# A change to a kernel

A Trainium2 kernel in raw Bass for eight cores. Each change is traced through the code before it is run; then its result is given, and at the end why.

## The inputs

From the reference program:

~~~python
kernel_name = 'mk_xattn_seq_d2_seqx_r8_72f5ce'
~~~

The reference program's inputs, by name, type and shape, before any split over the cores:

~~~text
x: float32 [64, 128, 160]
ctx_768: float32 [64, 120, 96]
L0_xattn_n1_g: float32 [160]
L0_xattn_n1_b: float32 [160]
L0_xattn_q1: float32 [160, 160]
L0_xattn_k1: float32 [160, 160]
L0_xattn_v1: float32 [160, 160]
L0_xattn_o1_w: float32 [160, 160]
L0_xattn_o1_b: float32 [160]
L0_xattn_n2_g: float32 [160]
L0_xattn_n2_b: float32 [160]
L0_xattn_q2: float32 [160, 160]
L0_xattn_k2: float32 [96, 160]
L0_xattn_v2: float32 [96, 160]
L0_xattn_o2_w: float32 [160, 160]
L0_xattn_o2_b: float32 [160]
L0_xattn_n3_g: float32 [160]
L0_xattn_n3_b: float32 [160]
L0_xattn_ff_w1: float32 [160, 1280]
L0_xattn_ff_b1: float32 [1280]
L0_xattn_ff_w2: float32 [640, 160]
L0_xattn_ff_b2: float32 [160]
L1_xattn_Wq: float32 [160, 160]
L1_xattn_Wk: float32 [96, 160]
L1_xattn_Wv: float32 [96, 160]
L1_xattn_Wq_ca: float32 [4, 160]
L1_xattn_Wk_ca: float32 [96, 160]
L1_xattn_Wv_ca: float32 [96, 160]
L1_xattn_Wout: float32 [160, 160]
L1_xattn_b_out: float32 [160]
~~~

## The kernel

This version passes the check below. Parts that the changes do not touch are left out, as marked.

~~~python
import concourse.bass as bass
from concourse import mybir
from contextlib import ExitStack
F32 = mybir.dt.float32
F32R = mybir.dt.float32r
ALU = mybir.AluOpType
ACT = mybir.ActivationFunctionType
AX = mybir.AxisListType
CORES = 8
B, N, D = 64 // CORES, 128, 160
NC_, C = 120, 96
H, DH = 20, 8
D0, D1 = 128, 32
GROUPS = H // 4
# ... lines 15 to 17 left out
HL, DL = 8, 20
CA = 4
NE = NC_ - CA
LA, LB = 80, 80
J = 2 * B
# ... lines 23 to 30 left out
def split_stack(ap, slots):
    v = ap.rearrange("p (n k d) -> p n k d", k=4, d=DH)
    return v[:, :, slots, :]
class Pack:
    def __init__(self, nc, ctx, name, pieces, cuts=()):
# ... lines 36 to 39 left out
        self.sb = ctx.enter_context(nc.sbuf_tensor(f"{name}_sb", [128, self.width], F32))
    def load(self, queue, d, chunk=0):
        cols = slice(self.bounds[chunk], self.bounds[chunk + 1])
        queue.dma_start(self.sb[:, cols], d[self.name][:, cols]).then_inc(self.loaded[chunk], 16)
    def wait(self, eng, a=0, b=None):
        for loaded in self.loaded[a:b]:
            eng.wait_ge(loaded, 16)
    def piece(self, name, rows=128):
        at = 0
        for n, cols in self.pieces:
# ... lines 50 to 57 stand in the diff
SELF_CUT = (2 * 3 * D,)
FF_CUTS, LAST_CUTS = (640, 1280, 1920, 2560), (480, 960, 1440)
class Memory:
    def __init__(self, nc, ctx):
        def sb(name, shape, dt=F32):
            return ctx.enter_context(nc.sbuf_tensor(name, shape, dt))
        def sem(name):
            return ctx.enter_context(nc.semaphore(name))
        self.X, self.XG = sb("X", [N, B, D]), sb("XG", [N, B, D])
        self.MV, self.rstd = sb("MV", [N, B, 2]), sb("rstd", [N, B])
        self.veps, self.eps, self.half = sb("veps", [N, B]), sb("eps", [N, 1]), sb("half", [N, 1])
        self.table, self.zero, self.zero_ready = sb("table", [N, 1]), sb("zero", [N, 1]), sem("zero_ready")
# ... lines 70 to 76 stand in the diff
        self.cross_w = Pack(nc, ctx, "cross_pack", CROSS_PIECES)
        self.ff_w = Pack(nc, ctx, "ff_pack", FF_PIECES, FF_CUTS)
        self.last_w = Pack(nc, ctx, "last_pack", LAST_PIECES, LAST_CUTS)
        self.norm1_loaded, self.vectors_loaded, self.ctx_loaded = (
            sem(n) for n in ("norm1_loaded", "vectors_loaded", "ctx_loaded"))
# ... lines 82 to 84 left out
    def inverse_deviation(self, pool, a, b, nth):
        shape = [N, b - a]
        pool.tensor_tensor(self.veps[:, a:b].unsqueeze(2), self.MV[:, a:b, 1:2],
                           self.eps[:, :].unsqueeze(2).broadcast_to(shape + [1]), ALU.add).then_inc(self.rstd_step, 1)
        pool.wait_ge(self.rstd_step, 2 * nth + 1)
        pool.tensor_tensor(self.rstd[:, a:b], self.veps[:, a:b], self.half[:, :].broadcast_to(shape), ALU.pow)\
# ... lines 91 to 93 left out
    def centre(self, dve, j, ln):
        dve.scalar_tensor_tensor(self.XG[:, j, :], self.X[:, j, :], self.MV[:, j, 0:1], self.LN[:, ln, :],
                                 op0=ALU.subtract, op1=ALU.mult).then_inc(self.centred, 1)
def setup(nc, ctx, M, d):
    sem = lambda n: ctx.enter_context(nc.semaphore(n))
# ... lines 99 to 106 left out
    def sync(sp):
        load_x(sp, 0)
        load_vectors(sp, 0, 2, M.norm1_loaded)
        M.self_w.load(sp, d, 0)
        load_x(sp, 1)
        load_x(sp, 2)
# ... lines 113 to 119 stand in the diff
        pool.memset(M.ident[:, :], 0.0).then_inc(zeroed, 1)
        pool.memset(M.half[:, :], -0.5).then_inc(zeroed, 1)
        pool.memset(M.eps[:, :], EPS).then_inc(zeroed, 1)
        pool.wait_ge(zeroed, 3)
        pool.affine_select(out=M.ident[:, :], in_=M.ident[:, :], compare_op=ALU.not_equal, fill=1.0, base=0,
# ... lines 125 to 150 left out
class Norm:
    def __init__(self, nc, ctx, M, tag):
        def sb(name, shape, dt=F32):
            return ctx.enter_context(nc.sbuf_tensor(f"{name}_{tag}", shape, dt))
        self.M = M
        self.h, self.hs = sb("h", [N, 2, D]), sb("hs", [N, 2, 4, D1], F32R)
# ... lines 157 to 159 left out
    def scale(self, dve, k, nth, j, ln):
        u, M = k % 2, self.M
# ... lines 162 to 165 left out
        dve.scalar_tensor_tensor(self.h[:, u, :], M.XG[:, j, :], M.rstd[:, j:j + 1], M.LN[:, ln + 1, :],
                                 op0=ALU.mult, op1=ALU.add).then_inc(self.h_ready, 1)
    def split_tail(self, pool, k):
# ... lines 169 to 171 left out
        tail = self.h[:, u, D0:D].unsqueeze(1).broadcast_to([N, 2, D1])
        pool.tensor_copy(hs[:, 0::2, :], tail).then_inc(self.step, 1)
        pool.wait_ge(self.step, NORM_STEPS * k + 1)
        high = hs[:, 0:1, :].bitcast(F32).broadcast_to([N, 2, D1])
        pool.tensor_tensor(hs[:, 1::2, :], tail, high, ALU.subtract).then_inc(self.step, 1)
def stack_weight(eng, raw, out, done, base):
    eng.tensor_copy(out, raw).then_inc(done, 1)
    eng.wait_ge(done, base + 1)
    eng.tensor_tensor(out[64:128], raw[64:128], out[64:128].bitcast(F32), ALU.subtract).then_inc(done, 1)
# ... lines 181 to 183 left out
        def sb(name, shape):
            return ctx.enter_context(nc.sbuf_tensor(f"{name}_a", shape, F32R))
        self.turned = sb("turned", [128, T_BUFS, 2 * GROUPS, N])
        self.kB, self.qB = sb("kB", [128, 2, GROUPS, 4, N]), sb("qB", [128, 2, GROUPS, 4, N])
def attention(nc, ctx, M, blocks):
    def sb(name, shape, dt=F32):
        return ctx.enter_context(nc.sbuf_tensor(f"{name}_a", shape, dt))
    def sem(name):
        return ctx.enter_context(nc.semaphore(f"{name}_a"))
    weights = (M.self_w, M.cross_w)
# ... lines 194 to 196 left out
    qs, ks = sb("qs", [N, H * 32], F32R), sb("ks", [N, H * 32], F32R)
    V_BUFS, RING = 5, 12
    negmax, parts = sb("negmax", [N, 2, H]), sb("parts", [N, 2, H], F32R)
    mT = sb("mT", [2 * H, 2, N])
# ... lines 201 to 207 stand in the diff
        sem(n) for n in ("hT_ready", "qkv_done", "high_ready", "v_copied", "low_ready", "v_ready"))
    turned, turned_copied, s_done, s_reduced = (sem(n) for n in ("turned", "turned_copied", "s_done", "s_reduced"))
    kB_loaded, qB_loaded = [sem("kB_loaded0"), sem("kB_loaded1")], [sem("qB_loaded0"), sem("qB_loaded1")]
# ... lines 211 to 213 left out
    num_copied, num_turned, rec_ready, a_ready, a_turned, aT_ready = (
        sem(n) for n in ("num_copied", "num_turned", "rec_ready", "a_ready", "a_turned", "aT_ready"))
    o_done, x_ready, bias_added = sem("o_done"), sem("x_ready"), sem("bias_added")
    S, T, PV, OUT, TURN, TURN2 = M.ps[0:2], M.ps[2:4], M.ps[4], M.ps[5], M.ps[6], M.ps[7]
    QKV = [OUT, T[0], T[1], PV] + [OUT] * (J - 4)
    num, num_turned_ps = PV[:, 0:256], PV[:, 256:512]
    scale = DH ** -0.5
# ... lines 221 to 223 left out
    def keys(j):
        return NC_ if j >= B else N
# ... lines 226 to 229 left out
    def stages(order, first, last):
        def at(step, j, *which):
            if 0 <= j < J:
                step(j, *which)
        for i in range(first, last):
            order(i, at)
    def sync(sp, weights_at):
        def key_blocks(j):
# ... lines 238 to 242 left out
            for r in range(4):
                rows = slice(32 * r, 32 * r + 32)
                sp.dma_start(blocks.kB[rows, j % 2, :, r, :].bitcast(F32),
                             blocks.turned[rows, j % T_BUFS, 5:10, :].bitcast(F32)).then_inc(kB_loaded[j % 2], 16)
        def query_blocks(j):
# ... lines 248 to 252 left out
            for r in range(4):
                rows = slice(32 * r, 32 * r + 32)
                sp.dma_start(blocks.qB[rows, j % 2, :, r, :].bitcast(F32),
                             blocks.turned[rows, j % T_BUFS, 0:5, :].bitcast(F32)).then_inc(qB_loaded[j % 2], 16)
        def maxima(j):
            sp.wait_ge(mT_ready, j + 1)
            sp.wait_ge(qB_loaded[j % 2], loads(j, Q_LOADS))
            for s in range(2):
                to = blocks.qB[24 + s:25 + s, j % 2, :, :, :].rearrange("p g r n -> p (g r) n").bitcast(F32)
                sp.dma_start(to, mT[H * s:H * s + H, j % 2, :]).then_inc(max_loaded[j % 2], 16)
# ... lines 263 to 268 left out
    def gpsimd(pool, rstd_at_start, midway):
# ... lines 270 to 280 left out
        def place_v(j):
# ... lines 282 to 287 left out
            nk = keys(j)
            src = v[0:nk, j % V_BUFS, :].rearrange("p (n e) -> p n e", e=DH)
            to = bass.AP(vpad, u * H * 32, [[2 * H * 32, nk], [4 * 32 + DH, 3], [32, 4], [1, DH]])
# ... lines 291 to 296 stand in the diff
            pool.wait_ge(M.centred, j + 1)
            x = M.X[:, j % B, :]
            pool.tensor_tensor(x, x, M.BIAS[:, j // B, :], ALU.add).then_inc(bias_added, 1)
        def split_max(j):
# ... lines 301 to 305 left out
            pool.tensor_tensor(parts[:, 1, :], negmax[:, j % 2, :], parts[:, 0, :].bitcast(F32), ALU.subtract)\
# ... lines 307 to 322 left out
        def order(i, at):
            at(split_max, i)
# ... lines 325 to 331 stand in the diff
            if i >= -1:
                at(split_tail, i + LOOKAHEAD + 1)
        stages(order, FIRST, LAST)
    def scalar(act, midway):
        def blank_keys(u):
            act.wait_ge(M.zero_ready, 1)
            for g in range(GROUPS):
                last = act.activation(blocks.kB[:, u, g, :, :], M.zero[:, :].unsqueeze(2).broadcast_to([128, 4, N]), ACT.Copy)
            last.then_inc(kB_blank, 1)
        def high_halves(j):
# ... lines 342 to 347 left out
            q4 = QKV[j][:, 0:D].rearrange("p (n d) -> p n d", d=DH).unsqueeze(2).broadcast_to([N, H, 2, DH])
            k4 = QKV[j][0:nk, D:2 * D].rearrange("p (n d) -> p n d", d=DH).unsqueeze(2).broadcast_to([nk, H, 2, DH])
            act.activation(split_stack(qs[:, :], slice(0, 3, 2)), q4, ACT.Copy).then_inc(high_ready, 1)
            act.activation(split_stack(ks[0:nk, :], slice(0, 2)), k4, ACT.Copy).then_inc(high_ready, 1)
            act.activation(v[0:nk, j % V_BUFS, :], QKV[j][0:nk, 2 * D:3 * D], ACT.Copy).then_inc(v_copied, 1)
        def copy_turned(j, part):
# ... lines 354 to 357 left out
            bank = (TURN, S[j] if j < 2 else TURN, TURN2)[part]
            act.activation(blocks.turned[:, j % T_BUFS, a:b, :], bank[:, 0:128 * (b - a)].rearrange("p (g n) -> p g n", n=N),
                           ACT.Copy).then_inc(turned_copied, 1)
# ... lines 361 to 366 left out
        def copy_num(j):
# ... lines 368 to 370 left out
            act.activation(numS[:, :], num, ACT.Copy).then_inc(num_copied, 1)
        def copy_aT(j):
# ... lines 373 to 379 stand in the diff
            at(exps, i - 1, 1)
            at(copy_turned, i + 3, 0)
# ... lines 382 to 387 left out
            at(exps, i - 1, 4)
            midway(i, 0)
# ... lines 390 to 395 stand in the diff
            norm.scale(dve, j, j, j % B, 2 * (j // B))
        def split_weights(cross):
            W, done = weights[cross], w_split[cross]
            W.wait(dve, 0, 1)
            stack_weight(dve, W.piece("wq_raw"), wqs[cross][:, :], done, 0)
# ... lines 401 to 406 left out
        def low_halves(j):
# ... lines 408 to 412 left out
            q = QKV[j][:, 0:D].rearrange("p (n d) -> p n d", d=DH).unsqueeze(2)
            k = QKV[j][0:nk, D:2 * D].rearrange("p (n d) -> p n d", d=DH).unsqueeze(2)
            dve.tensor_tensor(split_stack(qs[:, :], slice(1, 2)), q, split_stack(qs[:, :], slice(0, 1)).bitcast(F32),
                              ALU.subtract).then_inc(low_ready, 1)
            dve.tensor_tensor(split_stack(ks[0:nk, :], slice(2, 3)), k, split_stack(ks[0:nk, :], slice(0, 1)).bitcast(F32),
                              ALU.subtract).then_inc(low_ready, 1)
# ... lines 419 to 425 left out
        def copy_max(j):
# ... lines 427 to 429 left out
            dve.tensor_copy(mT[:, j % 2, :], TURN2[0:2 * H, 0:N]).then_inc(mT_ready, 1)
        def divide(j):
            dve.wait_ge(num_turned, j + 1)
            by_head = num_turned_ps.rearrange("p (h c) -> p h c", c=32)
            dve.reciprocal(rec[:, :, :], by_head[:, :, 24:27]).then_inc(rec_ready, 1)
# ... lines 435 to 443 stand in the diff
            x = M.X[:, j % B, :]
            dve.tensor_tensor(x, OUT[:, 0:D], x, ALU.add).then_inc(x_ready, 1)
# ... lines 446 to 483 left out
    def tensor(pe, before_max, midway):
        def turn_h(j):
# ... lines 486 to 494 left out
            pe.transpose(TURN2[:, 256:384], norm.h[:, u, 0:D0], M.ident[:, :])
            pe.transpose(TURN2[:, 384:512], norm.hs[:, u].rearrange("p k d -> p (k d)").bitcast(F32), M.ident[:, :])\
              .then_inc(norm.h_used, 1)
        def project(j):
            cross = j // B
            W, nq = weights[cross], (1 if cross else 3) * D
            if j % B == 0:
                pe.wait_ge(w_split[cross], 2)
                W.wait(pe, 0, 1)
# ... lines 504 to 507 left out
                pe.wait_ge(x_ready, j - 6)
            pe.matmul(QKV[j][:, 0:nq], hT[:, :], W.piece("wq0"), start=True, stop=False)
# ... lines 510 to 516 stand in the diff
            if part == 0:
# ... lines 518 to 524 stand in the diff
            elif j < 2:
                pe.wait_ge(hT_ready, 2 * (j + 3))
            elif j + 1 < J:
# ... lines 528 to 531 left out
            bank = (TURN, S[j] if j < 2 else TURN, TURN2)[part]
            for n in range(a, b):
                src, g = (qs, n) if n < GROUPS else (ks, n - GROUPS)
                last = pe.transpose(bank[:, 128 * (n - a):128 * (n - a) + 128], src[:, 128 * g:128 * g + 128].bitcast(F32),
                                    M.ident[:, :])
# ... lines 537 to 546 left out
        def turn_max(j):
# ... lines 548 to 550 left out
            pe.transpose(TURN2[0:2 * H, 0:N], parts[:, :, :].rearrange("p s n -> p (s n)").bitcast(F32), M.ident[:, :])\
# ... lines 552 to 559 left out
                      blocks.qB[:, j % 2, g, :, :].rearrange("p r n -> p (r n)"), start=True, stop=True).then_inc(t_done, 1)
        def weighted(j, g):
            pe.wait_ge(p_ready, 5 * j + g + 1)
# ... lines 563 to 569 stand in the diff
                                 pT[0:nk, (5 * j + g) % RING, 128 * r:128 * r + 128], start=(g == 0), stop=(g in (2, 4)),
                                 skip_group_check=True)
            last.then_inc(pv_done, 1)
        def turn_num(j):
            pe.wait_ge(num_copied, j + 1)
# ... lines 575 to 598 stand in the diff
            at(scores_turned, i - 1, 1)
            at(weighted, i - 2, 4)
            midway(pe, i, 0)
# ... lines 602 to 656 left out
def fold_keys(nc, ctx, M, attn):
    def sb(name, shape):
        return ctx.enter_context(nc.sbuf_tensor(f"{name}_k", shape, F32))
    sem = lambda n: ctx.enter_context(nc.semaphore(n))
    W = M.last_w
# ... lines 662 to 664 left out
    ca32 = sb("ca32", [C, B, HL, CA])
# ... lines 666 to 668 left out
    k2_done, k2_ready, k2b_ready, folded, wk2_ready = (
        sem(n) for n in ("k2_done", "k2_ready", "k2b_ready", "folded", "wk2_ready"))
    BANK, VALUES = M.ps[6], M.ps[4]
# ... lines 672 to 678 stand in the diff
        pe.wait_ge(ca32_ready, 1)
        pe.wait_ge(attn.x_ready, J)
        for t in range(2):
            last = pe.matmul(VALUES[0:LA, 256 * t:256 * t + 256], W.piece("wvca", C)[:, LA * t:LA * t + LA],
                             ca32[:, :, :, :].rearrange("p b n t -> p (b n t)"), start=True, stop=True)
        last.then_inc(v2_done, 1)
    def vector_values(dve):
        W.wait(dve)
        dve.wait_ge(v2_done, 1)
        shape = [LA, 2, B, HL * CA]
        mask = W.piece("vmask", LA).rearrange("p (t n) -> p t n", t=2)
        dve.tensor_tensor(v2T[:, :, :, :], VALUES[0:LA, :].rearrange("p (t b n) -> p t b n", t=2, b=B),
                          mask.unsqueeze(2).broadcast_to(shape), ALU.mult).then_inc(v2_ready, 1)
    def tensor_values_out(pe):
        pe.wait_ge(v2_ready, 1)
        pe.wait_ge(wk2_ready, 1)
        wout = W.piece("wout", LA).rearrange("p (t n) -> p t n", t=2)
# ... lines 696 to 700 left out
    def scalar_values_out(act):
        act.wait_ge(v2w_done, 1)
        act.activation(v2w[:, :, :], BANK[:, 0:2 * D].rearrange("p (g n) -> p g n", g=B // 4), ACT.Copy)\
           .then_inc(v2w_ready, 1)
    def tensor_keys(pe):
        W.wait(pe)
# ... lines 707 to 713 stand in the diff
        for s, (r0, r1, _) in enumerate(parts):
            last = act.activation(k2[0:r1 - r0, s, :], BANK[0:r1 - r0, B * CA * s:B * CA * s + B * CA], ACT.Copy)
        last.then_inc(k2_ready, 1)
    def gpsimd(pool):
        W.wait(pool)
        pool.wait_ge(k2_ready, 1)
        for s, (r0, r1, n) in enumerate(parts):
            shape = [r1 - r0, B, HL, CA]
            mask = W.piece("kmask_" + n, r1 - r0).rearrange("p (n t) -> p n t", t=CA)
            pool.tensor_tensor(k2b[0:r1 - r0, s, :].rearrange("p (b n t) -> p b n t", b=B, t=CA),
                               k2[0:r1 - r0, s, :].rearrange("p (b t) -> p b t", t=CA).unsqueeze(2).broadcast_to(shape),
                               mask.unsqueeze(1).broadcast_to(shape), ALU.mult).then_inc(k2b_ready, 1)
    def tensor_fold(pe):
        pe.wait_ge(k2b_ready, 2)
        for t in range(2):
            for s, (r0, r1, n) in enumerate(parts):
                last = pe.matmul(BANK[0:LA, 256 * t:256 * t + 256], W.piece("wqT_" + n, r1 - r0)[:, LA * t:LA * t + LA],
                                 k2b[0:r1 - r0, s, :], start=(s == 0), stop=(s == 1))
        last.then_inc(folded, 1)
    def scalar_fold(act):
        act.wait_ge(folded, 1)
        for t in range(2):
            last = act.activation(wk2[:, :, 32 * t:32 * t + 32],
                                  BANK[0:LA, 256 * t:256 * t + 256].rearrange("p (b n) -> p b n", b=B), ACT.Copy)
# ... lines 738 to 744 left out
def feed_forward(nc, ctx, M, attn, fold):
    G, Q, PARTS = B // 4, 4, 8
    def sb(name, shape, dt=F32):
        return ctx.enter_context(nc.sbuf_tensor(f"{name}_f", shape, dt))
    def sem(name):
        return ctx.enter_context(nc.semaphore(f"{name}_f"))
    W = M.ff_w
    w1, w1_raw, b1 = W.piece("w1"), W.piece("w1_raw"), W.piece("b1")
    w2 = W.piece("w2").rearrange("p (t n) -> p t n", t=FT)
# ... lines 754 to 760 left out
        sem(n) for n in ("up_done", "gate_ready", "f_ready", "down_done", "x_ready"))
    A, GP, DOWN = (M.ps[1], M.ps[3]), (M.ps[0], M.ps[2]), M.ps[4:6]
    TR = M.ps[7]
    def split_weights(pool, part):
        cols = slice(2 * FF // PARTS * part, 2 * FF // PARTS * (part + 1))
        W.wait(pool)
        stack_weight(pool, w1_raw[:, cols], w1s[:, cols], w_split, 4 * part)
# ... lines 768 to 770 left out
        pool.tensor_tensor(w1_low[:, cols], w1[:, cols], w1_high[:, cols].bitcast(F32), ALU.subtract).then_inc(w_split, 1)
# ... lines 772 to 777 left out
    def copy_hT(act, k, u, q):
# ... lines 779 to 781 left out
        act.activation(hT[:, u, N * q:N * q + N], TR[:, 0:128], ACT.Copy).then_inc(hT_ready, 1)
        act.activation(hsT[:, u, N * q:N * q + N], TR[:, 128:256], ACT.Copy).then_inc(hT_ready, 1)
    def low_part(dve, k, q):
        cols = slice(N * q, N * q + N)
# ... lines 786 to 788 left out
        dve.tensor_tensor(hT_low[k % 2][:, cols], TR[:, 0:128], hT[:, k % 2, cols].bitcast(F32), ALU.subtract)\
           .then_inc(low_ready, 1)
    def gelu(act, k, t):
        u = k % 2
        if k == 0 and t == 0:
            W.wait(act)
# ... lines 795 to 799 left out
    def gated(dve, k, u, t):
        dve.wait_ge(gate_ready, FT * k + t + 1)
        if k == 0:
            dve.wait_ge(attn.pv_done, attn.RING * 6 + t + 1)
            if t == 0:
                W.wait(dve)
        if t == 0 and k >= 2:
            dve.wait_ge(down_done, Q * (k - 1))
        dve.scalar_tensor_tensor(f[:, u, t, :], A[(u + t) % 2][:, :], b1[:, t:t + 1], gate[:, (u + t) % 2, :],
                                 ALU.add, ALU.mult).then_inc(f_ready, 1)
# ... lines 810 to 817 left out
    def turn_h(pe, j):
# ... lines 819 to 824 left out
        pe.transpose(TR[:, 0:128], norm.h[:, j % 2, 0:D0], M.ident[:, :])
        pe.transpose(TR[:, 128:256], norm.hs[:, j % 2].rearrange("p k d -> p (k d)").bitcast(F32), M.ident[:, :])\
          .then_inc(norm.h_used, 1)
    def up_tile(pe, k, t):
# ... lines 829 to 839 left out
        for bank, at in ((GP, FF), (A, 0)):
            out, cols = bank[(u + t) % 2][:, :], slice(at + 128 * t, at + 128 * t + 128)
# ... lines 842 to 863 left out
def second_block(nc, ctx, M, d, out, attn, ffn, fold):
    def sb(name, shape, dt=F32):
        return ctx.enter_context(nc.sbuf_tensor(f"{name}_l", shape, dt))
    def sem(name):
# ... lines 868 to 874 stand in the diff
    RING, V_BUFS, K_BUFS = 6, 4, 3
    qs, ks, k1s = sb("qs", [N, HL, SLOT], F32R), sb("ks", [NE, HL, SLOT], F32R), sb("k1s", [N, 128], F32R)
    qd, kd = sb("qd", [128, 2, PAIRS, N], F32R), sb("kd", [128, K_BUFS, PAIRS, NE], F32R)
    k1d = sb("k1d", [CAR, K_BUFS, N], F32R)
    qB, kB = sb("qB", [128, 2, PAIRS, 2, N], F32R), sb("kB", [128, 2, PAIRS, 2, N], F32R)
    k1B, caB = sb("k1B", [CAK, HL, N], F32R), sb("caB", [CAR, 2, HL, C], F32R)
    cad = sb("cad", [CAK, B, C], F32R)
    pT = sb("pT", [128, RING, 512])
    ca_raw = pT[0:CAK, 0:2, :].rearrange("p u n -> p (u n)")[:, 0:B * C].rearrange("p (b n) -> p b n", b=B)
    vpad, xpad = sb("vpad", [NE, V_BUFS, HL, 32]), sb("xpad", [N, 2, HL, 32])
    negmax, parts, mT = sb("negmax", [N, 2, 2 * HL]), sb("parts", [N, 2, 2 * HL], F32R), sb("mT", [4 * HL, 2, N])
    numS, num1S = sb("numS", [128, 2 * N]), sb("num1S", [128, 2 * C])
    rec, rec1 = sb("rec", [N, HL]), sb("rec1", [C, HL])
    hs, hs1 = sb("hs", [N, D]), sb("hs1", [C, D])
    hsT, hs1T = sb("hsT", [LA, 2, 2 * N]), sb("hs1T", [LA, 2 * C])
    xT = sb("xT", [LA, 2 * N])
    p2, sum2, max2 = sb("p2", [C, 3, 32]), sb("sum2", [C, 2, HL]), sb("max2", [C, HL])
# ... lines 892 to 894 left out
        sem(n) for n in ("spare_zeroed", "qB_blank", "kB_blank", "pads_zeroed"))
    x_turned, xT_ready, projected, high_ready, v_copied, low_ready = (
        sem(n) for n in ("x_turned", "xT_ready", "projected", "high_ready", "v_copied", "low_ready"))
# ... lines 898 to 901 left out
        sem(n) for n in ("s_done", "s_reduced", "parts_ready", "max_turned", "mT_ready"))
    t_done, p_ready, pv_done = sem("t_done"), sem("p_ready"), sem("pv_done")
    num_copied, num_turned, rec_ready, hs_ready, hs_turned, hsT_ready = (
        sem(n) for n in ("num_copied", "num_turned", "rec_ready", "hs_ready", "hs_turned", "hsT_ready"))
    num1_copied, num1_turned, rec1_ready, hs1_ready, hs1_turned, hs1T_ready = (
        sem(n) for n in ("num1_copied", "num1_turned", "rec1_ready", "hs1_ready", "hs1_turned", "hs1T_ready"))
    xpad_copied, bias_added = sem("xpad_copied"), sem("bias_added")
    s2_done, max2_ready, e2_ready, sum2_ready, p2_ready, p2_turned, p2T_ready = (
        sem(n) for n in ("s2_done", "max2_ready", "e2_ready", "sum2_ready", "p2_ready", "p2_turned", "p2T_ready"))
    out_done, y_ready = sem("out_done"), sem("y_ready")
    stored = [sem("stored0"), sem("stored1")]
    S, T, PV, PV1, TURN, PRJ = M.ps[0:2], M.ps[2:4], M.ps[4], M.ps[5], M.ps[6], M.ps[7]
    num, numT_ps, hsT_ps = PV[:, 0:2 * N], PV[:, 256:512], PV[0:LA, 0:2 * N]
    num1, num1T_ps, hs1T_ps, s2_ps = PV1[:, 0:2 * C], PV1[0:C, 192:448], PV1[0:LA, 0:2 * C], PV1[0:C, 448:480]
    OUT = TURN[:, 0:D]
    QK, KV, xT_ps, maxT_ps = PRJ[:, 0:D + 32], PRJ[0:NE, 192:512], PRJ[0:LA, 0:2 * N], PRJ[0:4 * HL, 0:N]
# ... lines 918 to 920 left out
        def at(step, j, *which):
            if 0 <= j < B:
                step(j, *which)
# ... lines 924 to 929 left out
    def headed(ap):
        return ap.rearrange("p (n d) -> p n d", d=DL).unsqueeze(2)
    def p2_rows(i):
        return slice(32 * (i % 4), 32 * (i % 4) + 32)
# ... lines 934 to 936 left out
    def sync(sp):
        def key_blocks(j):
# ... lines 939 to 943 left out
            for s in range(2):
                rows = slice(SLOT * s, SLOT * s + SLOT)
                sp.dma_start(kB[rows, j % 2, :, s, 0:NE].bitcast(F32), kd[rows, j % K_BUFS, :, :].bitcast(F32))\
                  .then_inc(kB_loaded[j % 2], 16)
        def query_blocks(j):
# ... lines 949 to 953 left out
            for s in range(2):
                rows = slice(SLOT * s, SLOT * s + SLOT)
                sp.dma_start(qB[rows, j % 2, :, s, :].bitcast(F32), qd[rows, j % 2, :, :].bitcast(F32))\
                  .then_inc(qB_loaded[j % 2], 16)
        def maxima(j):
            sp.wait_ge(mT_ready, j + 1)
            sp.wait_ge(qB_loaded[j % 2], loads(j, 2 * 16))
            for s in range(2):
                to = qB[3 * DL + s:3 * DL + s + 1, j % 2, :, :, :].rearrange("p g r n -> p (g r) n").bitcast(F32)
                sp.dma_start(to, mT[2 * HL * s:2 * HL * s + HL, j % 2, :]).then_inc(max_loaded[j % 2], 16)
        def maxima1(j):
            sp.wait_ge(mT_ready, j + 1)
            sp.wait_ge(caB_ready, j + 1)
            for s in range(2):
                to = caB[CAK + s:CAK + s + 1, j % 2, :, :].bitcast(F32)
                sp.dma_start(to, mT[2 * HL * s + HL:2 * HL * s + 2 * HL, j % 2, 0:C]).then_inc(max1_loaded[j % 2], 16)
# ... lines 970 to 984 left out
    def zero(pool):
# ... lines 986 to 997 left out
    def blank_queries(act, u):
        act.wait_ge(attn.t_done, 5 * J)
        for g in range(PAIRS // 2):
            last = act.activation(qB[:, u, 2 * g:2 * g + 2, :, :].rearrange("p g r n -> p (g r) n"),
                                  M.zero[:, :].unsqueeze(2).broadcast_to([128, 4, N]), ACT.Copy)
        last.then_inc(qB_blank, 1)
    def scalar_ca(act):
        act.wait_ge(ca_loaded, 16)
        act.activation(cad[:, :, :], ca_raw, ACT.Copy).then_inc(ca_high, 1)
    def vector_ca(dve):
        dve.wait_ge(ca_high, 1)
        low = slice(32, 64)
        dve.tensor_tensor(cad[low], ca_raw[low], cad[low].bitcast(F32), ALU.subtract).then_inc(ca_ready, 1)
    def gpsimd(pool):
# ... lines 1012 to 1019 left out
        def place_keys(j):
# ... lines 1021 to 1024 left out
            pool.tensor_tensor(k1B[:, :, :], k1d[0:CAK, j % K_BUFS, :].bitcast(F32).unsqueeze(1).broadcast_to(shape),
                               own.unsqueeze(2).broadcast_to(shape), ALU.mult).then_inc(k1B_ready, 1)
        def place_ca(j):
# ... lines 1028 to 1032 left out
            pool.tensor_tensor(caB[0:CAK, j % 2, :, :], cad[:, j, :].bitcast(F32).unsqueeze(1).broadcast_to(shape),
                               own.unsqueeze(2).broadcast_to(shape), ALU.mult).then_inc(caB_ready, 1)
# ... lines 1035 to 1050 left out
        W.wait(pool)
        stages(order, -2, B)
    def copy_turned(act, j, part):
# ... lines 1054 to 1066 left out
        else:
# ... lines 1068 to 1070 left out
            act.activation(k1d[:, j % K_BUFS, :], TURN[0:CAR, 0:N], ACT.Copy).then_inc(turned_copied, 1)
    def high_halves(act, j):
# ... lines 1073 to 1079 left out
        act.activation(k1s[:, 0:64].rearrange("p (k n) -> p k n", k=2), QK[:, D:D + 32].unsqueeze(1).broadcast_to([N, 2, 32]),
                       ACT.Copy).then_inc(high_ready, 1)
# ... lines 1082 to 1087 left out
    def scalar(act, first_stage, last_stage):
# ... lines 1089 to 1097 left out
        def copy_num(j):
# ... lines 1099 to 1101 left out
            act.activation(numS[:, :], num, ACT.Copy).then_inc(num_copied, 1)
        def copy_num1(j):
# ... lines 1104 to 1106 left out
            act.activation(num1S[:, :], num1, ACT.Copy).then_inc(num1_copied, 1)
        def copy_hs1T(j):
# ... lines 1109 to 1111 left out
            act.activation(hs1T[:, :], hs1T_ps, ACT.Copy).then_inc(hs1T_ready, 1)
        def copy_hsT(j):
# ... lines 1114 to 1116 left out
            act.activation(hsT[:, j % 2, :], hsT_ps, ACT.Copy).then_inc(hsT_ready, 1)
# ... lines 1118 to 1120 left out
        def copy_p2T(j):
# ... lines 1122 to 1124 left out
            act.activation(p2T[p2_rows(j), :], PRJ[p2_rows(j), 0:N], ACT.Copy).then_inc(p2T_ready, 1)
# ... lines 1126 to 1151 left out
    def low_halves(dve, j):
# ... lines 1153 to 1156 left out
        for stack, from_, slots in ((ks, KV[:, 0:D], (0, 2)), (qs, QK[:, 0:D], (0, 1))):
            high, low = (parted(stack, slice(k, k + 1)) for k in slots)
            dve.tensor_tensor(low, headed(from_), high.bitcast(F32), ALU.subtract).then_inc(low_ready, 1)
        dve.tensor_tensor(k1s[:, 64:CAK], QK[:, D:D + 32], k1s[:, 0:32].bitcast(F32), ALU.subtract).then_inc(low_ready, 1)
    def vector(dve, first_stage, last_stage, between=None):
# ... lines 1162 to 1176 left out
        def divide(j):
            dve.wait_ge(num_turned, j + 1)
            by_head = numT_ps.rearrange("p (h c) -> p h c", c=32)
            dve.reciprocal(rec[:, :].unsqueeze(2), by_head[:, :, DL:DL + 1]).then_inc(rec_ready, 1)
# ... lines 1181 to 1183 left out
            dve.tensor_tensor(hs[:, :].rearrange("p (h d) -> p h d", d=DL), by_head[:, :, 0:DL],
                              rec[:, :].unsqueeze(2).broadcast_to([N, HL, DL]), ALU.mult).then_inc(hs_ready, 1)
        def divide1(j):
            dve.wait_ge(num1_turned, j + 1)
            by_head = num1T_ps.rearrange("p (h c) -> p h c", c=32)
            dve.reciprocal(rec1[:, :].unsqueeze(2), by_head[:, :, DL:DL + 1]).then_inc(rec1_ready, 1)
# ... lines 1190 to 1192 left out
            dve.tensor_tensor(hs1[:, :].rearrange("p (h d) -> p h d", d=DL), by_head[:, :, 0:DL],
                              rec1[:, :].unsqueeze(2).broadcast_to([C, HL, DL]), ALU.mult).then_inc(hs1_ready, 1)
        def less_max2(j):
# ... lines 1196 to 1201 left out
            dve.tensor_tensor(p2[:, 0, :].rearrange("p (n t) -> p n t", t=CA), s2,
                              max2[:, :].unsqueeze(2).broadcast_to([C, HL, CA]), ALU.subtract).then_inc(max2_ready, 1)
        def divide2(j):
# ... lines 1205 to 1212 left out
            dve.tensor_tensor(p2[:, 2, :].rearrange("p (n t) -> p n t", t=CA), e2,
                              sum2[:, 1, :].unsqueeze(2).broadcast_to([C, HL, CA]), ALU.mult).then_inc(p2_ready, 1)
        def result(j):
# ... lines 1216 to 1220 left out
            dve.tensor_tensor(yt[:, u, :], OUT, M.X[:, j, :], ALU.add).then_inc(y_ready, 1)
# ... lines 1222 to 1285 left out
    def tensor(pe, first_stage, between):
        def scores(j, n):
# ... lines 1288 to 1302 left out
            else:
                heads = slice(4 * (n - 2), 4 * (n - 2) + 4)
# ... lines 1305 to 1317 left out
        def scores_turned(j, n):
# ... lines 1319 to 1331 left out
            else:
                heads = slice(4 * (n - 2), 4 * (n - 2) + 4)
# ... lines 1334 to 1336 left out
        def weighted(j, n):
# ... lines 1338 to 1349 left out
            for r in range(4):
                if n < 2:
                    to, values, rows, cols = num, vpad[:, j % V_BUFS, 4 * n + r, :], NE, N
                else:
                    to, values, rows, cols = num1, xpad[:, j % 2, 4 * (n - 2) + r, :], N, C
# ... lines 1355 to 1385 left out
        def turn_p2(j):
# ... lines 1387 to 1390 left out
            pe.matmul(PRJ[p2_rows(j), 0:N], p2[:, 2, :], E[:, :], start=True, stop=True).then_inc(p2_turned, 1)
        def project_main(j):
# ... lines 1393 to 1396 left out
            for t in range(2):
                pe.matmul(OUT, hsT[:, j % 2, N * t:N * t + N], wout[:, t, :], start=(t == 0), stop=False)
        def project_last(j):
            mine = p2_rows(j)
            pe.wait_ge(p2T_ready, j + 1)
            pe.matmul(OUT, p2T[mine, :], fold.v2w[mine, j // 4, :], start=False, stop=True,
# ... lines 1403 to 1501 left out
    P.sync_start, P.sync, P.zero, P.zero_blocks, P.blank_queries, P.gpsimd = sync_start, sync, zero, zero_blocks, blank_queries, gpsimd
# ... lines 1503 to 1508 left out
def layouts(given):
    import numpy as np
    def rows(a):
        to = np.zeros((128, a.shape[1]), a.dtype)
        to[0:a.shape[0]] = a
        return to
    def joined(pieces, of):
# ... lines 1516 to 1529 stand in the diff
    wqa = np.zeros((D, D + HL * CA), np.float32)
    wqa[:, 0:D] = given["L1_xattn_Wq"]
    spread = np.zeros((C, N), np.float32)
    kmask = np.zeros((D, HL * CA), np.float32)
    for n in range(HL):
        mine = slice(DL * n, DL * n + DL)
# ... lines 1536 to 1538 left out
    own = (np.arange(96)[:, None] % 32 // CA == np.arange(HL)[None, :]).astype(np.float32)
    spread[np.linspace(0, C - 1, N).astype(np.int64), np.arange(N)] = 1
    wout = given["L1_xattn_Wout"].reshape(2, LA, D).transpose(1, 0, 2).reshape(LA, 2 * D)
    wqT = given["L1_xattn_Wq"].T
    return {
# ... lines 1544 to 1554 stand in the diff
            "b1": first["ff_b1"].reshape(2 * FT, 128).T}),
        "last_pack": joined(LAST_PIECES, {
            "wqa_a": wqa[0:LA], "wqa_b": wqa[LA:D], "wkv": np.concatenate([given["L1_xattn_Wk"], given["L1_xattn_Wv"]], axis=1),
            "wvca": given["L1_xattn_Wv_ca"], "vmask": vmask, "spread": spread, "wout": wout, "wkca": given["L1_xattn_Wk_ca"],
            "kmask_a": kmask[0:LA], "kmask_b": kmask[LA:D], "wqT_a": wqT[0:LA], "wqT_b": wqT[LA:D], "own": own}),
    }
def build(nc, d, out):
    ctx = ExitStack()
    with ctx:
        M = Memory(nc, ctx)
# ... lines 1565 to 1569 left out
        with ExitStack() as first:
            blocks.allocate(nc, first)
        last = second_block(nc, ctx, M, d, out, attn, ffn, fold)
# ... lines 1573 to 1587 left out
        def _(pool):
# ... lines 1589 to 1598 left out
            last.zero(pool)
# ... lines 1600 to 1740 left out
def kernel(**inputs):
# ... lines 1742 to 1748 left out
    for core in range(CORES):
        context = given["ctx_768"][B * core:B * core + B]
        arrays = {**shared, "x": given["x"][B * core:B * core + B], "ctxT": context.transpose(2, 0, 1),
                  "ca": np.tile(context[:, NE:].transpose(1, 0, 2), (3 * HL, 1, 1))}
# ... lines 1753 to 1759 left out
~~~

## The check

Each version is built for the chip and then run in the instruction-level simulator with its race detector on. The run must end, and the outputs must be finite and agree with the reference within bounds. A version can fail by a data race, a semaphore race, a deadlock, NaN or inf, wrong values, a read of memory that it has not written, or a refusal by the build. The simulator fills memory that was never written with NaN and refuses most reads of bytes that still belong to an earlier tile. The race detector takes semaphore waits and drains, with what follows from them, as order. Queue order serves between TensorE's matmuls and transposes, except in the row-tile case below; on another engine it does not order a compute instruction's write after an earlier compute instruction's read, whatever the distance. It also counts as data races, when nothing orders them, two engines on one PSUM bank and 32-partition quadrant, reads included; two matmuls from different row tiles of one tiling mode into one bank and quadrant; and two Pool instructions in which different Q7 cores both read or both write the same 16 partitions, the cores being counted from each operand's start partition. A wait on an engine's compute instruction covers its earlier compute instructions. Most reads of SBUF or PSUM bytes last written under another tensor's name are refused, padding included.

## Change 1, to the kernel above

~~~diff
--- before.py
+++ after.py
@@ -50,8 +50,8 @@
             if n == name:
                 return self.sb[0:rows, at:at + cols]
             at += cols
-SELF_PIECES = [("wq0", 3 * D), ("wq_raw", 3 * D), ("wo0", D), ("wo1", D)]
-CROSS_PIECES = [("wq0", D), ("wq_raw", D), ("wkv", 2 * D), ("wo0", D), ("wo1", D)]
+SELF_PIECES = [("wq0", 3 * D), ("wq_raw", 3 * D), ("wo0", D), ("wo_raw", D)]
+CROSS_PIECES = [("wq0", D), ("wq_raw", D), ("wkv", 2 * D), ("wo0", D), ("wo_raw", D)]
 FF_PIECES = [("w1", 2 * FF), ("w1_raw", 2 * FF), ("w2", FT * D), ("b1", 2 * FT)]
 LAST_PIECES = [("wqa_a", D + 32), ("wqa_b", D + 32), ("wkv", 2 * D), ("wvca", D), ("vmask", 2 * HL * CA), ("spread", N),
                ("wout", 2 * D), ("wkca", D), ("kmask_a", HL * CA), ("kmask_b", HL * CA), ("wqT_a", D), ("wqT_b", D), ("own", HL)]
@@ -70,7 +70,7 @@
         self.stats = sb("stats", [N, B, 6])
         self.VEC = sb("VEC", [N, len(VECTORS), D])
         self.LN, self.BIAS = self.VEC[:, 0:6, :], self.VEC[:, 6:10, :]
-        self.ctxT = sb("ctxT", [C, B, NC_])
+        self.ctxT, self.ctx_spare = sb("ctxT", [128, B, NC_]), sem("ctx_spare")
         self.ident = sb("ident", [128, 128])
         self.ps = [ctx.enter_context(nc.psum_tensor(f"bank{i}", [128, 512], F32)) for i in range(8)]
         self.self_w = Pack(nc, ctx, "self_pack", SELF_PIECES, SELF_CUT)
@@ -113,7 +113,7 @@
         M.self_w.load(sp, d, 1)
         load_vectors(sp, 2, len(VECTORS), M.vectors_loaded)
     def sync_cross(sp):
-        sp.dma_start(M.ctxT[:, :, :], d["ctxT"]).then_inc(M.ctx_loaded, 16)
+        sp.dma_start(M.ctxT[0:C, :, :], d["ctxT"]).then_inc(M.ctx_loaded, 16)
         M.cross_w.load(sp, d)
     def gpsimd(pool):
         pool.memset(M.zero[:, :], 0.0).then_inc(M.zero_ready, 1)
@@ -201,7 +201,10 @@
     pT = sb("pT", [128, RING, 512])
     v, vpad = sb("v", [128, V_BUFS, D]), sb("vpad", [128, 2, H, 32])
     numS, rec = sb("numS", [128, 256]), sb("rec", [N, 8, 3])
-    a, aT = sb("a", [N, 2, 96]), sb("aT", [128, 256])
+    a, a_tail = sb("a", [N, D]), sb("a_tail", [N, 4, D1], F32R)
+    aT, a_tailT = sb("aT", [128, N]), sb("a_tailT", [128, N], F32R)
+    wos = (sb("wos_self", [128, D], F32R), sb("wos_cross", [128, D], F32R))
+    wo_split, a_split = [sem("wo_split_self"), sem("wo_split_cross")], sem("a_split")
     w_split, zeroed = [sem("w_split_self"), sem("w_split_cross")], sem("zeroed")
     kB_blank, qB_blank = sem("kB_blank"), [sem("qB_blank0"), sem("qB_blank1")]
     hT_ready, qkv_done, high_ready, v_copied, low_ready, v_ready = (
@@ -291,6 +294,20 @@
             pool.tensor_copy(to, src[:, 0:12, :].rearrange("p (g r) e -> p g r e", r=4)).then_inc(v_ready, 1)
             to = bass.AP(vpad, u * H * 32 + 12 * 32, [[2 * H * 32, nk], [4 * 32 + DH, 2], [32, 4], [1, DH]])
             pool.tensor_copy(to, src[:, 12:20, :].rearrange("p (g r) e -> p g r e", r=4)).then_inc(v_ready, 1)
+        def split_out_weights(cross):
+            W = weights[cross]
+            W.wait(pool)
+            stack_weight(pool, W.piece("wo_raw"), wos[cross][:, :], wo_split[cross], 0)
+            pool.wait_ge(wo_split[cross], 2)
+        def split_a(j):
+            pool.wait_ge(a_ready, 2 * (j + 1))
+            if j >= 1:
+                pool.wait_ge(a_turned, j)
+            tail = a[:, D0:D].unsqueeze(1).broadcast_to([N, 2, D1])
+            pool.tensor_copy(a_tail[:, 0::2, :], tail).then_inc(a_split, 1)
+            pool.wait_ge(a_split, 2 * j + 1)
+            high = a_tail[:, 0:1, :].bitcast(F32).broadcast_to([N, 2, D1])
+            pool.tensor_tensor(a_tail[:, 1::2, :], tail, high, ALU.subtract).then_inc(a_split, 1)
         def add_bias(j):
             if j == 0:
                 pool.wait_ge(M.vectors_loaded, 16)
@@ -325,7 +342,10 @@
             if J - LOOKAHEAD <= i < J:
                 midway(i)
             at(place_v, i)
+            at(split_a, i - 2)
             at(add_bias, i + 1)
+            if i == -1 or i == 5:
+                split_out_weights(int(i > 0))
             at(deviate, i - 3)
             if not J - LOOKAHEAD <= i < J:
                 midway(i)
@@ -373,7 +393,8 @@
             act.wait_ge(a_turned, j + 1)
             if j >= 1:
                 act.wait_ge(o_done, j)
-            act.activation(aT[0:96, :], TURN[0:96, 0:256], ACT.Copy).then_inc(aT_ready, 1)
+            act.activation(aT[:, :], TURN[:, 0:128], ACT.Copy).then_inc(aT_ready, 1)
+            act.activation(a_tailT[:, :], TURN[:, 128:256], ACT.Copy).then_inc(aT_ready, 1)
         def order(i, at):
             at(exps, i - 1, 0)
             at(copy_num, i - 2)
@@ -390,6 +411,8 @@
             at(copy_aT, i - 2)
         blank_keys(0)
         blank_keys(1)
+        act.activation(M.ctxT[C:128, :, :], M.zero[C:128, :].unsqueeze(2).broadcast_to([128 - C, B, NC_]), ACT.Copy)\
+           .then_inc(M.ctx_spare, 1)
         stages(order, FIRST, LAST)
     def vector(dve, begin, midway):
         def normalise(j):
@@ -435,9 +458,12 @@
             dve.wait_ge(rec_ready, j + 1)
             if j >= 1:
                 dve.wait_ge(a_turned, j)
-            dve.tensor_tensor(a[:, :, :].rearrange("p b (r i d) -> p (b r) i d", i=3, d=DH),
-                              by_head[:, :, 0:24].rearrange("p h (i d) -> p h i d", d=DH),
-                              rec[:, :, :].unsqueeze(3).broadcast_to([N, 8, 3, DH]), ALU.mult).then_inc(a_ready, 1)
+            for at, heads, strips in ((0, by_head[:, 0:4, 0:24], slice(0, 3)), (96, by_head[:, 4:8, 0:16], slice(0, 2))):
+                n, half = strips.stop, at // 96
+                dve.tensor_tensor(a[:, at:at + 32 * n].rearrange("p (i r d) -> p r i d", r=4, d=DH),
+                                  heads.rearrange("p r (i d) -> p r i d", d=DH),
+                                  rec[:, 4 * half:4 * half + 4, strips].unsqueeze(3).broadcast_to([N, 4, n, DH]), ALU.mult)\
+                    .then_inc(a_ready, 1)
         def residual(j):
             dve.wait_ge(o_done, j + 1)
             dve.wait_ge(bias_added, j + 1)
@@ -510,7 +536,8 @@
             last = pe.matmul(QKV[j][:, 0:nq], hsT[:, :], wqs[cross][:, :], start=False, stop=True)
             if cross:
                 pe.wait_ge(M.ctx_loaded, 16)
-                last = pe.matmul(QKV[j][0:NC_, D:3 * D], M.ctxT[:, j % B, :], W.piece("wkv", C), start=True, stop=True)
+                pe.wait_ge(M.ctx_spare, 1)
+                last = pe.matmul(QKV[j][0:NC_, D:3 * D], M.ctxT[:, j % B, :], W.piece("wkv"), start=True, stop=True)
             last.then_inc(qkv_done, 1)
         def turn_stack(j, part):
             pe.wait_ge(low_ready, 2 * (j + 1))
@@ -518,7 +545,7 @@
                 if j >= 1:
                     pe.wait_ge(turned_copied, 3 * (j - 1) + 2)
                 if j >= 6:
-                    pe.wait_ge(aT_ready, j - 5)
+                    pe.wait_ge(aT_ready, 2 * (j - 5))
             elif part == 1:
                 if j >= 2:
                     pe.wait_ge(turned_copied, 3 * j + 1)
@@ -563,7 +590,7 @@
             if g == 0:
                 pe.wait_ge(v_ready, 2 * (j + 1))
                 if j >= 1:
-                    pe.wait_ge(a_ready, j)
+                    pe.wait_ge(a_ready, 2 * j)
             nk, at = keys(j), 128 * place(g)[0]
             for r in range(4):
                 last = pe.matmul(num[32 * r:32 * r + 32, at:at + 128], vpad[0:nk, j % 2, 4 * g + r, :],
@@ -575,24 +602,24 @@
             pe.transpose(num_turned_ps[:, 0:128], numS[:, 0:128], M.ident[:, :])
             pe.transpose(num_turned_ps[:, 128:256], numS[:, 128:256], M.ident[:, :]).then_inc(num_turned, 1)
         def turn_a(j):
-            pe.wait_ge(a_ready, j + 1)
+            pe.wait_ge(a_split, 2 * (j + 1))
             pe.wait_ge(turned_copied, min(3 * (j + 5) + 2, 3 * J))
             if j >= 1:
-                pe.wait_ge(aT_ready, j)
-            for b in range(2):
-                last = pe.transpose(TURN[0:96, 128 * b:128 * b + 128], a[:, b, :], M.ident[:, :])
-            last.then_inc(a_turned, 1)
+                pe.wait_ge(aT_ready, 2 * j)
+            pe.transpose(TURN[:, 0:128], a[:, 0:D0], M.ident[:, :])
+            pe.transpose(TURN[:, 128:256], a_tail[:, :, :].rearrange("p k d -> p (k d)").bitcast(F32), M.ident[:, :])\
+              .then_inc(a_turned, 1)
         def project_out(j):
             W = weights[j // B]
             if j % B == 0:
                 W.wait(pe)
-            pe.wait_ge(aT_ready, j + 1)
+                pe.wait_ge(wo_split[j // B], 2)
+            pe.wait_ge(aT_ready, 2 * (j + 1))
             pe.wait_ge(low_ready, 2 * min(j + 7, J))
             if j >= 1:
                 pe.wait_ge(x_ready, j)
-            for b in range(2):
-                last = pe.matmul(OUT[:, 0:D], aT[0:96, 128 * b:128 * b + 128], W.piece(f"wo{b}", 96), start=(b == 0),
-                                 stop=(b == 1))
+            pe.matmul(OUT[:, 0:D], aT[:, :], W.piece("wo0"), start=True, stop=False)
+            last = pe.matmul(OUT[:, 0:D], a_tailT[:, :], wos[j // B][:, :], start=False, stop=True)
             last.then_inc(o_done, 1)
         def order(i, at):
             at(scores_turned, i - 1, 0)
@@ -672,7 +699,7 @@
     def repeat_ca(pool):
         pool.wait_ge(M.ctx_loaded, 16)
         for n in range(HL):
-            last = pool.tensor_copy(ca32[:, :, n, :], M.ctxT[:, :, NE:NC_])
+            last = pool.tensor_copy(ca32[:, :, n, :], M.ctxT[0:C, :, NE:NC_])
         last.then_inc(ca32_ready, 1)
     def tensor_values(pe):
         W.wait(pe)
@@ -707,7 +734,7 @@
         pe.wait_ge(attn.x_ready, J)
         for s, (r0, r1, _) in enumerate(parts):
             last = pe.matmul(BANK[0:r1 - r0, B * CA * s:B * CA * s + B * CA], W.piece("wkca", C)[:, r0:r1],
-                             M.ctxT[:, :, NE:NC_], start=True, stop=True)
+                             M.ctxT[0:C, :, NE:NC_], start=True, stop=True)
         last.then_inc(k2_done, 1)
     def scalar_keys(act):
         act.wait_ge(k2_done, 1)
@@ -868,7 +895,7 @@
         return ctx.enter_context(nc.semaphore(f"{name}_l"))
     W = M.last_w
     wqa = W.piece("wqa_a", LA), W.piece("wqa_b", LB)
-    wkv, E = W.piece("wkv", C), W.piece("spread", C)
+    wkv, E = W.piece("wkv"), W.piece("spread", C)
     wout = W.piece("wout", LA).rearrange("p (t n) -> p t n", t=2)
     own = W.piece("own", 96)
     PAIRS, SLOT, CAK, CAR = HL // 2, 64, 96, 98
@@ -1516,14 +1543,6 @@
         parts = [rows(of[name]) for name, _ in pieces]
         assert [a.shape[1] for a in parts] == [cols for _, cols in pieces]
         return np.concatenate(parts, axis=1)
-    def out_heads(wo, b):
-        to = np.zeros((96, D), wo.dtype)
-        for r in range(4):
-            for i in range(3):
-                n = 4 * (3 * b + i) + r
-                if n < H:
-                    to[24 * r + DH * i:24 * r + DH * i + DH] = wo[DH * n:DH * n + DH]
-        return to
     first = {n[len("L0_xattn_"):]: a for n, a in given.items() if n.startswith("L0_xattn_")}
     qkv = np.concatenate([first["q1"], first["k1"], first["v1"]], axis=1)
     w1, w2 = first["ff_w1"], first["ff_w2"]
@@ -1544,11 +1563,11 @@
         "vectors": np.tile(np.stack([given[name] for name in VECTORS]), (N, 1, 1)),
         "self_pack": joined(SELF_PIECES, {
             "wq0": qkv[0:D0], "wq_raw": np.concatenate([qkv[D0:D]] * 4),
-            "wo0": out_heads(first["o1_w"], 0), "wo1": out_heads(first["o1_w"], 1)}),
+            "wo0": first["o1_w"][0:D0], "wo_raw": np.concatenate([first["o1_w"][D0:D]] * 4)}),
         "cross_pack": joined(CROSS_PIECES, {
             "wq0": first["q2"][0:D0], "wq_raw": np.concatenate([first["q2"][D0:D]] * 4),
             "wkv": np.concatenate([first["k2"], first["v2"]], axis=1),
-            "wo0": out_heads(first["o2_w"], 0), "wo1": out_heads(first["o2_w"], 1)}),
+            "wo0": first["o2_w"][0:D0], "wo_raw": np.concatenate([first["o2_w"][D0:D]] * 4)}),
         "ff_pack": joined(FF_PIECES, {
             "w1": w1[0:D0], "w1_raw": np.concatenate([w1[D0:D]] * 4),
             "w2": w2.reshape(FT, 128, D).transpose(1, 0, 2).reshape(128, FT * D),
~~~

### Trace

1. The hunks in order, facts only.
 - Piece lists: `wo1` becomes `wo_raw`, still D = 160 columns, so both pack widths stay.
 - Memory: `ctxT` grows from C = 96 to 128 partitions, and semaphore `ctx_spare` is new. `sync_cross` loads rows 0:C only.
 - Attention buffers: `a` [N,160], `a_tail` [N,4,32] F32R, `aT` [128,128], `a_tailT` F32R, two `wos`, semaphores `wo_split` (two) and `a_split`.
 - Pool: new `split_out_weights` and `split_a`, placed in `order`.
 - ScalarE: `copy_aT` makes two copies of TURN (bank 6) with two increments, and `ctxT[96:128]` is zeroed.
 - VectorE: `divide` writes `a` in two instructions, `a_ready` += 2 per block.
 - PE: K = 128 context product; `turn_stack`, `weighted`, `turn_a`, `project_out` with new thresholds.
 - `repeat_ca` and `tensor_keys` slice 0:C; `second_block` takes `wkv` with 128 rows; the host layouts change.

2. Are the 32 new rows of `ctxT` written before they are read? ScalarE runs `blank_keys(0)`, which waits `M.zero_ready`, then writes `M.ctxT[C:128]` from `M.zero[C:128]` and increments `ctx_spare`. The operand starts at partition 96 and covers 32. The DMA writes rows 0:96, so the two writers are disjoint. PE waits `ctx_loaded` 16 and `ctx_spare` 1 before its product. The weight side, `W.piece("wkv")`, has rows 96..127 from `rows()`, which builds `np.zeros((128, ...))`. The added products are 0·0, finite. Closed by `pe.wait_ge(M.ctx_spare, 1)`.

3. Does the last layer's `wkv` with 128 rows still match? `last_pack` goes through `joined` too, so its spare rows are loaded as zeros. The line that consumes it with `ctxT` is left out. A full `M.ctxT[:, j, ...]` there has 128 rows now, and PE already waited `ctx_spare` in the cross blocks. The printed users of the 96-row form, `repeat_ca` and `tensor_keys`, are sliced to 0:C, the latter beside `W.piece("wkca", C)`. Nothing printed disagrees.

4. Head order in `divide`. `place_v` puts group g's head r at a column step of 8 per group, groups 0..2 in the first half and 3..4 in the second. `by_head` is [N,8,32]; index 4·half + r, columns 8i..8i+7 hold head 4(3·half + i) + r. The first new write sends (r,i,d) to 32i + 8r + d, which is head 4i + r, columns 0..95. The second starts at 96 = 12·8 and uses i < 2, heads 12..19, ending at 160. `rec[:, 4*half:4*half+4, strips]` picks the matching reciprocals. Shapes are [N,4,3,8] and [N,4,2,8] on all operands, with one PSUM input. Three free dimensions that do not merge also occur in `vector_values` on this engine, so the form builds. The unused third slot of half 1 no longer reaches `a`.

5. The arithmetic. `a_tail` slots 0,2 get the rounded tail and slots 1,3 the remainder. `wo_raw` is rows 128:160 of the weight four times. `stack_weight` leaves partitions 0:64 high and 64:128 low. The contraction over 128 is hi·Whi + lo·Whi + hi·Wlo + lo·Wlo, the tail product. The head part is `aT` with `wo0`, rows 0:128. `start=True, stop=False` then `start=False, stop=True` in OUT is one group, as in `project`. Correct sum.

6. `stack_weight` on Pool: the copy covers partitions 0..127 and the subtraction 64..127. Cores counted from start partitions differ (4..7, then 0..3), so both reads of `raw[64:128]` and both writes need order. `eng.wait_ge(done, base + 1)` stands between; afterwards `pool.wait_ge(wo_split[cross], 2)`. The Trainium skill's GPSIMD page says consecutive Pool instructions are no barrier between cores and asks for exactly such a wait. In `split_a` all operands start at partition 0, and `a_split` 2j+1 sits between copy and subtraction. Closed.

7. Counts. j = 0: `divide` brings `a_ready` to 2, `split_a` waits 2, raises `a_split` to 2; `turn_a` waits 2; `a_turned` 1; `copy_aT` raises `aT_ready` to 2; `project_out` waits 2. j = 7: 16, 16, `a_turned` 8, `aT_ready` 16. j = 15: 32, 32, 16, 32. `weighted(j,0)` waits `a_ready` 2j, so both reads of PV for j-1 are over before that bank is rewritten. `turn_stack(6,0)` waits `aT_ready` 2, block 0's two copies.

8. Reuse of `a`: `divide(j)` waits `a_turned` j; `turn_a(j-1)` waited `a_split` 2j, so Pool's reads of the tail and PE's transpose are finished. `a_tail` is rewritten after `a_turned` j, the transpose that read it. `aT` and `a_tailT` are rewritten after `o_done` j, carried by the second matmul; the TensorE page states that matmuls complete in program order. `rec` for j+1 is written after `num_turned`, which follows `weighted(j+1,0)`'s wait on `a_ready` 2(j+1), past both readers. No pair remains open.

9. TURN: `turn_a` waits `turned_copied` up to 3(j+5)+2 and `aT_ready` 2j before writing columns 0:256 on all quadrants. ScalarE reads only after `a_turned`. The next `turn_stack` part 0 waits for both copies. Bank order holds.

10. Can Pool's new waits close a cycle? At stage i, `split_a(i-2)` waits `divide(i-2)`, fed by `turn_num(i-2)` on PE. Pool has already done `split_max(i)` and `place_v(i)`, so PE's `weighted(i-2,·)` and `scores_turned(i-1,·)` are fed. Behind it stand `add_bias(i+1)`, `deviate(i-3)` and `split_tail(i+LOOKAHEAD+1)`. `residual(i-2)` needs `add_bias(i-2)`, done at stage i-3. A cycle would need VectorE to scale from `deviate(i-3)` ahead of `divide(i-2)`, or PE to turn that very tail before `turn_num(i-2)`. The orders of VectorE and PE at those places are left out, and so is LOOKAHEAD. `project_out(j)` waits `low_ready` 2·min(j+7, J), that is, blocks to i+3 at stage i; if LOOKAHEAD is 4, `split_tail` at stage i makes i+5, two stages ahead of that. The printed lines show no cycle.

11. Pool's weight waits: stage -1 needs self chunk 1, stage 5 needs the cross pack. `project(8)` must wait for the same cross pack for PE, and `wo_split_cross` is first needed by `project_out(8)`, after stage 5. `sync_cross` has no wait of its own. No cycle seen.

12. Space per partition: -128 +512 -512 +512 +1280 = +1664 bytes; the total cannot be formed. `ctxT` adds partitions, not bytes per partition. Four semaphores are added.

13. Weighing: values, counts, reuse and bank order close. The riskiest new access is Pool's read of `a` in `split_a` against the next `divide`; `pe.wait_ge(a_split, 2 * (j + 1))` followed by VectorE's wait on `a_turned` closes it. The residual doubt is a deadlock through unprinted VectorE order. The forecast is that the version passes.

Verdict before the run: it passes the check (chance of passing: 75 in 100).

### Result

The version passed the check. It also gave the right result on a Trainium2 chip.

## Why change 1 passed

A near version failed with a data race:

~~~text
RaceCondition: Serialization hazard (Pool instruction with Q7 core 0 reading SBUF partitions 64-79 then Pool instruction with Q7 core 4 reading SBUF partitions 64-79): the earlier instruction is Pool instruction #37 and engine Pool is only synchronized with Pool instructions through #36 when the current instruction issues; two Q7 cores both reading, or both writing, the same 16 SBUF partitions at the same time can corrupt data and hang the Pool engine (seen on trn2 hardware). Make the Pool engine wait for the earlier instruction's completion before it issues the current one.
Earlier instruction:
[cut]
~~~

From that version to this one:

~~~diff
--- before.py
+++ after.py
@@ -299,4 +299,5 @@
             W.wait(pool)
             stack_weight(pool, W.piece("wo_raw"), wos[cross][:, :], wo_split[cross], 0)
+            pool.wait_ge(wo_split[cross], 2)
         def split_a(j):
             pool.wait_ge(a_ready, 2 * (j + 1))
~~~

The easiest place to break is Pool's weight split. `stack_weight` copies all 128 partitions and then subtracts on `out[64:128]`. Cores are counted from the operand's start partition, so the subtraction reads partitions 64-79 on core 0, while any full-height Pool instruction reads them on core 4. `eng.wait_ge(done, base + 1)` orders the copy before the subtraction. `pool.wait_ge(wo_split[cross], 2)` orders the subtraction before whatever Pool issues next.

The near version lacks only that second line, and its message fits. Pool instruction #37 has core 0 reading 64-79, with Pool synchronized only through #36. That is likely the subtraction, with #36 the copy already waited for. The later instruction has core 4 reading 64-79, likely a following Pool instruction that starts at partition 0; the cut message does not name it.

The rule is the message's: two Q7 cores must not both read, or both write, the same 16 partitions without a wait or an explicit drain. The Trainium skill's GPSIMD page supports it from the side: consecutive Pool instructions are no barrier between cores. PE's `pe.wait_ge(wo_split[j // B], 2)` orders PE only, so it could not replace Pool's own wait. Elsewhere, `split_a` starts every operand at partition 0 and keeps to one core map. The version passed the check and gave the right result on a chip.

The trace in hindsight. The forecast was right. 

Step 6 decided it: it counted cores "(4..7, then 0..3)" and quoted the trailing `pool.wait_ge(wo_split[cross], 2)`. It argued only the copy against the subtraction, though, and never said that the last wait guards against the next Pool instruction. Step 13 then named the read of `a` in `split_a` as the riskiest access.

Step 10 rested on left-out VectorE and PE orders and on a supposed LOOKAHEAD of 4. Step 3 left the last layer's use of `wkv` unseen, and step 12 could not form the space total. The pass settles these for this version: no deadlock, no mismatch and no refusal for space.

To carry over. When a helper that ends in a Pool instruction starting at a nonzero partition is called in a Pool stream, check for a Pool wait on that last instruction before a later one starting elsewhere reads or writes the same partitions. The waits inside the helper, and other engines' waits on its semaphore, do not cover this.
